# Reordering the late x operands of the Strassen stage: operands 9 and 10 exchanged, with the matching ring slots, waits, and ScalarE, VectorE and TensorE order

A Trainium2 kernel in raw Bass, reviewed for correctness before it was run.

## The reference

~~~python
import numpy as np
import jax
import jax.numpy as jnp
def _softmax(x, axis=-1):
    return jax.nn.softmax(x, axis=axis)
def _gelu(x):
    return jax.nn.gelu(x, approximate=True)
def _silu(x):
    return jax.nn.silu(x)
def _sigmoid(x):
    return jax.nn.sigmoid(x)
def _layernorm(x, axis=-1, eps=1e-05):
    m = jnp.mean(x, axis=axis, keepdims=True)
    v = jnp.var(x, axis=axis, keepdims=True)
    return (x - m) / jnp.sqrt(v + eps)
def _scatter_add(tgt, idx, src, axis=0):
    return tgt.at[idx].add(src)
def _segment_sum(src, seg, n):
    return jax.ops.segment_sum(src, seg, n)
kernel_name = 'mk_cond_resid_d4_seqx_r4_f276be'
def setup_inputs(seed: int=0):
    np.random.seed(seed)
    _w = jnp.asarray
    def _rec_inputs():
        import jax
        import jax.numpy as jnp
        _rk = jax.random.key(seed)
        x = -7.109e-05 + 0.9999 * jax.random.normal(jax.random.fold_in(_rk, 1), (32, 64, 1024), jnp.float32)
        _lenS = 64 - jax.random.randint(jax.random.fold_in(_rk, 7), (32,), 0, max(1, 64 // 4) + 1, jnp.int32)
        _lenS2 = 64 - jax.random.randint(jax.random.fold_in(_rk, 8), (32,), 0, max(1, 64 // 4) + 1, jnp.int32)
        itok_B_0_15 = jax.random.randint(jax.random.fold_in(_rk, 11), (32,), 0, 16, jnp.int32)
        itok_B_0_2 = jax.random.randint(jax.random.fold_in(_rk, 12), (32,), 0, 3, jnp.int32)
        itok_B_3_7 = jax.random.randint(jax.random.fold_in(_rk, 13), (32,), 3, 8, jnp.int32)
        return (x, itok_B_0_15, itok_B_0_2, itok_B_3_7)
    x, itok_B_0_15, itok_B_0_2, itok_B_3_7 = _rec_inputs()
    def _L0_cond_setup():
        import jax, jax.numpy as jnp
        import numpy as np
        NUM_CONDITIONS = 16
        IN_CH = 64
        OUT_CH = 64
        B = 64
        T = 1024
        key = jax.random.key(seed)
        k_x, k_w, k_c = jax.random.split(key, 3)
        x = jax.random.normal(k_x, (B, IN_CH, T), dtype=jnp.float32)
        bound = float(np.sqrt(6.0 / IN_CH))
        weights = jax.random.uniform(k_w, (NUM_CONDITIONS, IN_CH, OUT_CH), dtype=jnp.float32, minval=-bound, maxval=bound)
        condition = jax.random.randint(k_c, (B,), 0, NUM_CONDITIONS, dtype=jnp.int64)
        return {'x': x, 'weights': weights, 'condition': condition}
    _L0_cond_all = _L0_cond_setup()
    _L0_cond_in = {k: v for k, v in _L0_cond_all.items() if k in ('weights',)}
    del _L0_cond_all
    def _L1_cond_setup():
        import jax, jax.numpy as jnp
        import numpy as np
        B, C, T = (64, 64, 1024)
        S, D = (16, 64)
        key = jax.random.key(seed)
        k1, k2, k3 = jax.random.split(key, 3)
        x = jax.random.normal(k1, (B, C, T), dtype=jnp.float32)
        condition = jax.random.randint(k2, (B,), 0, S, dtype=jnp.int64)
        bound = float(np.sqrt(6.0 / C))
        weights = jax.random.uniform(k3, (S, C, D), dtype=jnp.float32, minval=-bound, maxval=bound)
        return {'x': x, 'condition': condition, 'weights': weights}
    _L1_cond_all = _L1_cond_setup()
    _L1_cond_in = {k: v for k, v in _L1_cond_all.items() if k in ('weights',)}
    del _L1_cond_all
    def _L2_cond_setup():
        import jax, jax.numpy as jnp
        import numpy as np
        B, S, D_IN, D_OUT = (4, 512, 1024, 1024)
        R, NUM_LABELERS = (32, 5)
        LORA_SCALING = 16 / 32
        key = jax.random.key(seed)
        k1, k2, k3, k4, k5 = jax.random.split(key, 5)
        x = jax.random.normal(k1, (B, S, D_IN), dtype=jnp.float32)
        labeler_index = jax.random.randint(k2, (B,), 0, NUM_LABELERS, dtype=jnp.int64)
        W = jax.random.normal(k3, (D_OUT, D_IN), dtype=jnp.float32) * 0.02
        lora_A = jax.random.normal(k4, (NUM_LABELERS, D_IN, R), dtype=jnp.float32) * 0.02
        lora_B_w = jax.random.normal(k5, (D_OUT, R), dtype=jnp.float32) * 0.02
        return {'x': x, 'labeler_index': labeler_index, 'W': W, 'lora_A': lora_A, 'lora_B_w': lora_B_w}
    _L2_cond_all = _L2_cond_setup()
    _L2_cond_in = {k: v for k, v in _L2_cond_all.items() if k in ('W', 'lora_A', 'lora_B_w')}
    del _L2_cond_all
    def _L3_cond_setup():
        import jax, jax.numpy as jnp
        import numpy as np
        MAX_LORAS, OUT, IN = (8, 1024, 1024)
        B, S = (4, 512)
        key = jax.random.key(seed)
        k1, k2, k3 = jax.random.split(key, 3)
        x = jax.random.normal(k1, (B, S, IN), dtype=jnp.float32)
        weight = jax.random.normal(k2, (MAX_LORAS, OUT, IN), dtype=jnp.float32) * 0.02
        adapter_ids = jax.random.randint(k3, (B,), 0, MAX_LORAS, dtype=jnp.int32)
        return {'x': x, 'weight': weight, 'adapter_ids': adapter_ids}
    _L3_cond_all = _L3_cond_setup()
    _L3_cond_in = {k: v for k, v in _L3_cond_all.items() if k in ('weight',)}
    del _L3_cond_all
    return {'x': x, 'itok_B_0_15': itok_B_0_15, 'itok_B_0_2': itok_B_0_2, 'itok_B_3_7': itok_B_3_7, 'L0_cond_weights': _L0_cond_in['weights'], 'L1_cond_weights': _L1_cond_in['weights'], 'L2_cond_W': _L2_cond_in['W'], 'L2_cond_lora_A': _L2_cond_in['lora_A'], 'L2_cond_lora_B_w': _L2_cond_in['lora_B_w'], 'L3_cond_weight': _L3_cond_in['weight']}
def reference(x, itok_B_0_15, itok_B_0_2, itok_B_3_7, L0_cond_weights, L1_cond_weights, L2_cond_W, L2_cond_lora_A, L2_cond_lora_B_w, L3_cond_weight):
    import jax
    import jax.numpy as jnp
    def _L0_cond_ref(x, weights, condition):
        import jax, jax.numpy as jnp
        import numpy as np
        NUM_CONDITIONS = 16
        IN_CH = 64
        OUT_CH = 64
        B = 64
        T = 1024
        W = weights[condition]
        return jnp.einsum('bct,bcd->bdt', x, W)
    def _L1_cond_ref(x, condition, weights):
        import jax, jax.numpy as jnp
        import numpy as np
        B, C, T = (64, 64, 1024)
        S, D = (16, 64)
        W = weights[condition]
        return jnp.einsum('bct,bcd->bdt', x, W)
    def _L2_cond_ref(x, labeler_index, W, lora_A, lora_B_w):
        import jax, jax.numpy as jnp
        import numpy as np
        B, S, D_IN, D_OUT = (4, 512, 1024, 1024)
        R, NUM_LABELERS = (32, 5)
        LORA_SCALING = 16 / 32
        base = jnp.einsum('bsi,oi->bso', x, W)
        labelers_A = lora_A[labeler_index]
        low = jnp.einsum('bsi,bir->bsr', x, labelers_A)
        delta = jnp.einsum('bsr,or->bso', low, lora_B_w) * LORA_SCALING
        return base + delta
    def _L3_cond_ref(x, weight, adapter_ids):
        import jax, jax.numpy as jnp
        import numpy as np
        MAX_LORAS, OUT, IN = (8, 1024, 1024)
        B, S = (4, 512)
        w = weight[adapter_ids]
        return jnp.einsum('bsi,boi->bso', x, w)
    x = x + _L0_cond_ref(x, L0_cond_weights, itok_B_0_15)
    x = x + _L1_cond_ref(x, itok_B_0_15, L1_cond_weights)
    x = x + _L2_cond_ref(x, itok_B_0_2, L2_cond_W, L2_cond_lora_A, L2_cond_lora_B_w)
    x = x + _L3_cond_ref(x, L3_cond_weight, itok_B_3_7)
    return x
_drawn_inputs = setup_inputs
def setup_inputs(seed=0):
    import zlib
    import numpy as np
    out = dict(_drawn_inputs(seed))
    spreads = {}
    factors = {}
    for name, (base, spread) in spreads.items():
        noise = np.random.default_rng([zlib.crc32(name.encode()), seed]).standard_normal(out[name].shape)
        drawn = base * np.exp(spread * noise) if base else spread * noise
        out[name] = jnp.asarray(drawn.astype(out[name].dtype))
    for name, factor in factors.items():
        out[name] = (out[name] * factor).astype(out[name].dtype)
    return out
~~~

## The kernel before

This version passed the check below.

Parts that the change does not touch are left out, as marked.

~~~python
import contextlib
import functools
import itertools
import numpy as np
import concourse.bass as bass
from concourse import mybir
F32 = mybir.dt.float32
F32R = mybir.dt.float32r
I32 = mybir.dt.int32
ALU = mybir.AluOpType
ACT = mybir.ActivationFunctionType
AX = mybir.AxisListType
P = 128
B, T, D = 32, 64, 1024
NC_, NL, R, NA = 16, 5, 32, 8
KT = D // P
PAIRS = B // 2
CH = 4
CT = B * T // CH
CB = B // CH
CP = PAIRS // CH
OPERANDS = 6
SLOTS = B // 2 + NA // 2
SURE = B // 2
ENDS = SURE - 1
LOOK = 2
RAW = 4
SEL = 4
RING = 12
UNIT = 2 * D
HALF = KT // 2
WARM = 18
CELLS = 616
BATCH0, BATCH1, SINGLE = (0, 5), (5, 5), (10, 1)
LOAD_A, LOAD_B = (11, 1), (12, 1)
THIS = (13, 4)
PLACE_A, PLACE_B, NEXT_A = (17, 2), (19, 2), (21, 2)
NEXT_B = PLACE_A
MORE = (23, 1)
END_AT = 2
WORD = 24
N_SLOTS, N_ACTIVE, ADAPTER = 0, 1, 2
HEAD = 16
PLACES = (PLACE_A, NEXT_A, PLACE_B)
AHEAD = {PLACE_A: 0, NEXT_A: 1, PLACE_B: 2}
C_E, C_B, C_TRI, C_AHEAD, C_PUT, C_SLOT = 0, NA, NA + B, NA + 2 * B, NA + 2 * B + 3, NA + 2 * B + 6
C_SIZE = C_SLOT + 3
# ... lines 48 to 59 left out
def build(nc, xt, indices, w0t, w1, wt, lora_a, lora_b, w3t, plan_c, eye_c, out):
# ... lines 61 to 90 left out
    b_split = sb("b_split", [P, D], F32R, offset=stage_at + 4 * D)
    low = sb("low", [P, CT], F32, offset=st_at)
    a_tab = sb("a_tab", [P, NL, KT, 2, R], F32R, offset=aT_at)
    sel_at = aT_at + 4 * NL * KT * 2 * R
    a_sel = sb("a_sel", [P, SEL, KT, 2, 2, R], F32R, offset=sel_at)
    leaf_sel = sb("leaf_sel", [P, 6, 2, 2 * P], F32R, offset=sel_at)
    b_at = aT_at + 4 * (NL * KT * 2 * R + SEL * KT * 4 * R)
    b_diff = sb("b_diff", [P, CT], F32R, offset=b_at)
    low_split = sb("low_split", [P, 2, CT], F32R, offset=b_at + 4 * CT)
    assert b_at + 4 * 3 * CT <= ring_at
    tiles_of = lambda half: slice(HALF, KT) if half == 1 else slice(0, HALF)
    cols_of = lambda half: slice(D // 2, D) if half == 1 else slice(0, D // 2)
    chunk = lambda c: slice(CT * c, CT * (c + 1))
    four = lambda ap: ap.rearrange("p (k n) -> p k n", k=HALF)
    ring_f = sb("ring_f", [P, RING * UNIT], F32, offset=ring_at)
    def out_block(half, c):
        return xT[:, tiles_of(half), chunk(c)]
    w_slot = lambda w: (1, 0, 2, 1, 2, 1)[w]
    x_slot = lambda n: (3, 4, 5, 3, 4, 5, 3, 4, 5, 4, 3, 4, 5, 3)[n]
    hi_of = lambda q: four(ring[:, 2 * UNIT * q:2 * UNIT * q + UNIT])
    lo_of = lambda q: four(ring[:, 2 * UNIT * q + UNIT:2 * UNIT * (q + 1)])
    raw_of = lambda q: four(ring_f[:, 2 * UNIT * q + UNIT:2 * UNIT * (q + 1)])
    both_of = lambda q: ring[:, 2 * UNIT * q:2 * UNIT * (q + 1)].rearrange("p (t k n) -> p t k n", t=2, k=HALF)
    kw = four(raw[:, 0:2, :].rearrange("p a n -> p (a n)"))
    stg = four(raw[:, 2:4, :].rearrange("p a n -> p (a n)"))
    b_raw = raw[:, 0, :]
    b_less = raw[:, 1, 0:CT]
    leaf_b_raw = raw[:, 1, CT:CT + 2 * P]
    a_raw = raw[:, 2:4, :].rearrange("p a n -> p (a n)")[:, 0:NL * KT * R]
    w1t, w2t, keep, b11 = out_block(2, 2), out_block(2, 3), out_block(1, 3), out_block(1, 2)
    later = w2t
    kw_flat, stg_flat = (raw[:, n:n + 2, :].rearrange("p a n -> p (a n)") for n in (0, 2))
    s1_flat = ring_f[:, (2 * w_slot(4) + 1) * UNIT:(2 * w_slot(4) + 2) * UNIT]
    flat_block = lambda src, a, half: src[a:a + 1, 2 - half:3 - half].rearrange("a b p k n -> p (a b k n)")
    diagonal_of = lambda ap: ap.rearrange("p (k m n) -> p (k m) n", k=HALF, n=P)[:, 0:HALF * HALF:HALF + 1, :]
    eye4 = eye[:, 0:P].unsqueeze(1).to_broadcast([P, HALF, P])
    t4_of = lambda j: out_block(2, j)
    x10_raw = raw_of(1)
    a22 = raw_of(0)
    quarter = lambda o, i: a22[:, 2 * (i - 1):2 * i, 2 * P * (o - 1):2 * P * o]
    as_leaf_w = lambda ap: ap.rearrange("p (k n) -> p k n", k=2)
    first_unit = [as_leaf_w(ring[:, D // 2 * n:D // 2 * (n + 1)]) for n in range(4)]
    a22_r = four(ring[:, UNIT:2 * UNIT])
    quarter_r = lambda o, i: a22_r[:, 2 * (i - 1):2 * i, 2 * P * (o - 1):2 * P * o]
    LEAF_RAW = {"A11": (1, 1), "A12": (1, 2), "A21": (2, 1), "A22": (2, 2),
                "S1": (2, 2), "S2": (2, 2), "S3": (2, 1), "S4": (1, 2)}
    leaf_w_raw = lambda name: quarter(*LEAF_RAW[name])
    sel_part = lambda n: leaf_sel[:, n, :, :]
    leaf_w = {"A11": (sel_part(0), quarter_r(1, 1)), "S1": (sel_part(1), sel_part(2)), "A12": (sel_part(3), sel_part(4)),
              "S2": (sel_part(5), quarter_r(2, 2)), "S3": (first_unit[2], quarter_r(2, 1)),
              "S4": (first_unit[3], quarter_r(1, 2)), "A22": (first_unit[0], first_unit[1])}
    block4 = lambda i, j: t4_of(j - 1)[:, 2 * (i - 1):2 * i, :]
    leaf_x_raw = {"B11": block4(1, 1), "T1": block4(1, 1), "T3": block4(1, 2), "B21": block4(2, 1), "T4": block4(2, 1),
                  "B22": block4(2, 2), "T2": block4(2, 2)}
    LEAF_UNITS = {"B11": 10, "T1": 11, "B21": 6, "T3": 7, "T2": 8, "B22": 9, "T4": 2}
    x_parts = lambda u: [ring[:, UNIT * u + D * n:UNIT * u + D * (n + 1)].rearrange("p (k n) -> p k n", k=2) for n in range(2)]
    leaf_x = {name: x_parts(u) for name, u in LEAF_UNITS.items()}
    LEAF = (("L1", "A11", "B11"), ("L5", "S1", "T1"), ("L2", "A12", "B21"), ("L6", "S2", "T2"), ("L3", "S4", "B22"),
            ("L7", "S3", "T3"), ("L4", "A22", "T4"))
    nth = lambda order, name: order.index(name) + 1
    in_w_hi = functools.partial(nth, ("A22", "A12", "A11", "S1", "S3", "S2", "S4"))
# ... lines 152 to 156 left out
    ps = [nc.alloc_psum_tensor(f"ps{i}", [P, 2, 512], F32) for i in range(4)]
    ps_low = ps[2]
    l2_banks = [ps[i][:, j, :] for i in (0, 1, 3) for j in range(2)]
    NB = len(l2_banks)
    LEAF_AT = 4 * HALF
    def ps_l2(phase, j, o):
        return l2_banks[(HALF * (2 * phase + j) + o) % NB]
    ps_x, ps_y, ps_z = ([l2_banks[(LEAF_AT + 2 * n + o) % NB] for o in range(2)] for n in range(3))
# ... lines 165 to 174 left out
    END_COLS = (slice(0, 512), slice(512, 768), slice(768, D))
    def end_acc(p, part):
        return (acc(p)[:, 0, :], acc(p)[:, 1, 0:256], acc(1 - p)[:, 1, 256:512])[part]
    TAIL = (slice(768, 896), slice(896, D))
    def tail_ps(p, half):
        return (acc(p)[:, 1, 0:128], acc(1 - p)[:, 1, 0:128])[half]
    def end_ps(p, part):
        return (acc(1 - p)[:, 0, :], acc(p)[:, 0, 0:256])[part]
    events = []
    low_events = lambda c: [("low", c, n) for n in range(CP)]
    events += [("P1", 0, o) for o in range(HALF)] + [("P1", 1, 0), ("P1", 1, 1)] + low_events(0)
    events += [("C11", 0, o) for o in range(HALF)] + [("P1", 1, 2), ("P1", 1, 3)] + low_events(1)
    events += [("C11", 1, o) for o in range(HALF)]
    for j in range(2):
        events += [(name, j, o) for name in ("P6", "P7") for o in range(HALF)]
    events += [(name, 0, o) for name, _, _ in LEAF for o in range(2)]
    for j in range(2):
        events += low_events(2 + j)
        events += [(name, j, o) for name in ("C22", "C12") for o in range(HALF)]
    at_event = {e: n + 1 for n, e in enumerate(events)}
    x_last = [("low", 0, 3), ("low", 1, 3), ("C11", 0, 3), ("C11", 1, 3), ("P6", 0, 3), ("P7", 0, 3), ("P6", 1, 3), ("P7", 1, 3),
              ("C22", 0, 1), ("low", 2, 3), ("C12", 0, 3), ("C22", 1, 1), ("low", 3, 3), ("C12", 1, 3)]
    x_before = lambda n: {8: ("L5", 0, 1), 9: ("L3", 0, 1), 10: ("L7", 0, 1), 11: x_last[9], 12: x_last[8],
                          13: x_last[10]}.get(n) or x_last[n - 3]
    w_last = [("P1", 1, 3), ("C11", 1, 3), ("P6", 1, 3), ("P7", 1, 3), ("C22", 1, 1), ("C12", 1, 3)]
    w_before = lambda w: max(v for v in range(w) if w_slot(v) == w_slot(w))
    IN_STG = ("a", "B12_0", "B11_1", "B11_0", "B11_1 again")
    in_stg = lambda name: 16 * (IN_STG.index(name) + 1)
    sem = {}
    def s(name):
        if name not in sem:
            sem[name] = nc.alloc_semaphore(name)
        return sem[name]
    def wait_l2(eng, event):
        eng.wait_ge(s("l2"), at_event[event])
    def x3_split(slot, k, start, n):
        at_slot = 2 * P * (slot % 2) + start
        return aT[:, 0, k, at_slot:at_slot + n]
    def r_tile(h):
        return aT[:, 1, 2 * h:2 * h + 2, :].rearrange("p k n -> p (k n)")
    tab = aT[:, 1, HALF:KT, :].rearrange("p k (c n) -> p (k c) n", n=P)
    def in_two(ap):
# ... lines 217 to 225 left out
    def slot_word(eng, slot):
        return eng.value_load(plan[0:1, HEAD + slot:HEAD + slot + 1], min_val=0, max_val=2 ** WORD - 1)
    def get(word, field):
        return (word >> field[0]) & (2 ** field[1] - 1)
    def batches(word):
# ... lines 231 to 248 left out
    with nc.Block() as block:
        @block.sync
        def _(sp):
            block_of = lambda src, a, half: src[a:a + 1, 2 - half:3 - half].rearrange("a b p k n -> p (a b k) n")
            x_block = lambda half, c: block_of(xt, c, half)
            w_block = lambda out_half, in_half: block_of(wt, 2 - out_half, in_half)
            def load_x(n, half, c):
                if n >= 3:
                    wait_l2(sp, x_before(n))
                sp.dma_start(raw_of(x_slot(n)), x_block(half, c)).then_inc(s(f"x_in{n}"), 16)
            def load_w(w, out_half, in_half):
                if w >= 3:
                    wait_l2(sp, w_last[w_before(w)])
                sp.dma_start(raw_of(w_slot(w)), w_block(out_half, in_half)).then_inc(s(f"w_in{w}"), 16)
            def load_stg(half, c):
                sp.dma_start(stg, x_block(half, c)).then_inc(s("stg"), 16)
            def load_kw(src):
                sp.dma_start(kw, src).then_inc(s("kw"), 16)
            def load_keep(c):
                sp.dma_start(keep, x_block(2, c)).then_inc(s("keep"), 16)
            for k in range(HALF):
                one = slice(k, k + 1)
                sp.dma_start(raw_of(w_slot(0))[:, one, :], w_block(1, 1)[:, one, :]).then_inc(s(f"w_in0_{k}"), 16)
                if k:
                    sp.dma_start(raw_of(x_slot(0))[:, one, :], x_block(1, 0)[:, one, :]).then_inc(s(f"x_in0_{k}"), 16)
                if k == 1:
                    sp.dma_start(w1_s, w1).then_inc(s("w1"), 16)
                    sp.dma_start(w0_s, w0t).then_inc(s("w0"), 16)
            load_x(1, 1, 1)
            sp.dma_start(a_raw, lora_a).then_inc(s("stg"), 16)
            load_x(2, 2, 0)
            sp.dma_start(b_raw, lora_b).then_inc(s("kw"), 16)
            load_w(1, 1, 2)
            sp.dma_start(w1t, w_block(2, 1)).then_inc(s("w1t"), 16)
            sp.dma_start(w2t, w_block(1, 1)).then_inc(s("w2t"), 16)
            def load_later(half, c):
                sp.dma_start(later, x_block(half, c)).then_inc(s("later"), 16)
            sp.wait_ge(s("b_split"), 4)
            sp.wait_ge(s("leaf_b"), 3)
# ... lines 288 to 291 left out
            load_stg(1, 2)
            sp.dma_start(b11, x_block(1, 0)).then_inc(s("b11"), 16)
            sp.wait_ge(s("seed"), HALF)
            sp.dma_start(t4_of(0), x_block(2, 0)).then_inc(s("B21_0"), 16)
            wait_l2(sp, ("C11", 1, 3))
            sp.dma_start(a22, w_block(2, 2)).then_inc(s("a22"), 16)
            sp.wait_ge(s("x_lo"), HALF * 6)
            load_keep(3)
            sp.wait_ge(s("w_lo"), HALF * 4)
            load_later(1, 3)
            sp.wait_ge(s("T4"), 1)
            load_stg(1, 1)
            sp.wait_ge(s("T3"), 2)
            load_later(2, 1)
            sp.wait_ge(s("T4"), 2)
            sp.wait_ge(s("x_lo"), HALF * 7)
            load_stg(1, 0)
            load_w(4, 1, 1)
            wait_l2(sp, w_last[3])
            sp.dma_start(x10_raw, x_block(2, 2)).then_inc(s("x_in10"), 16)
            load_x(9, 1, 2)
            sp.wait_ge(s("x_lo"), HALF * 9)
            load_stg(1, 1)
            sp.wait_ge(s("w_lo"), HALF * 6)
            load_kw(x_block(2, 3))
            load_x(12, 1, 3)
            def load_adapter(n, t0):
                e = sp.value_load(plan[0:1, bass.ds(n + ADAPTER, 1)], min_val=0, max_val=NA - 1)
                for t in range(t0, t0 + HALF):
                    sp.wait_ge(s("w_lo"), n * KT + (t + WBASE - RAW + 1))
                    src = w3t[bass.ds(e, 1), t * P:(t + 1) * P, :].rearrange("a p (q n) -> p (a q) n", q=2)
                    sp.dma_start(adapter_raw(t), src).then_inc(s(f"raw{t % RAW}"), 16)
            def first_adapters(k, t0):
                e = head(sp, ADAPTER + k, 0, NA - 1)
                for t in range(t0, t0 + HALF):
                    if k == 0 and t < RAW:
                        sp.wait_ge(s("x_lo"), HALF * (12 if t < 2 else 14))
                    else:
                        sp.wait_ge(s("w_lo"), KT * k + t + WBASE - RAW + 1)
                    src = w3t[bass.ds(e, 1), t * P:(t + 1) * P, :].rearrange("a p (q n) -> p (a q) n", q=2)
                    sp.dma_start(adapter_raw(t), src).then_inc(s(f"raw{t % RAW}"), 16)
            def store(p, word, name, summed=False):
                rows, single = batches(word), get(word, SINGLE)
                with sp.If(single < 1):
# ... lines 336 to 398 left out
        def _(pool):
# ... lines 400 to 450 left out
            w_eyes(a22, "A22")
            pool.wait_ge(s("stg"), in_stg("B11_0"))
            pool.dma_start(stg_flat, flat_block(xt, 2, 1), accum_op=ALU.add).then_inc(s("T1"), 16)
            pool.wait_ge(s("w_in4"), 16)
            pool.dma_start(s1_flat, kw_flat, accum_op=ALU.add).then_inc(s("S1_sum"), 16)
# ... lines 456 to 458 left out
            pool.tensor_tensor(v, v, eye4, ALU.add).then_inc(s("S1"), 1)
            pool.wait_ge(s("stg"), in_stg("B11_1 again"))
            pool.dma_start(stg_flat, flat_block(xt, 3, 1), accum_op=ALU.add).then_inc(s("T1"), 16)
            pool.wait_ge(s("low_lo"), 2 * CH)
            pool.wait_ge(s("low_hi"), 5 * CH)
# ... lines 464 to 496 left out
        def _(act):
            act.dma_start(raw_of(x_slot(0))[:, 0, :], xt[0, 1, :, 0, :]).then_inc(s("x_in0_0"), 16)
            act.dma_start(eye[:, :], eye_c).then_inc(s("eye"), 16)
            act.dma_start(toks[:, :, :], indices).then_inc(s("toks"), 16)
# ... lines 501 to 505 left out
            def x_hi(n, src, ks=slice(0, HALF)):
                act.activation(hi_of(x_slot(n))[:, ks, :], src[:, ks, :], ACT.Copy).then_inc(s("x_hi"), ks.stop - ks.start)
            halves = (slice(0, 2), slice(2, HALF))
            def w_loaded(w):
                act.wait_ge(s(f"w_in{w}"), 16)
                for ks in halves:
                    w_hi(w, raw_of(w_slot(w)), ks)
            def x_loaded(n):
                act.wait_ge(s(f"x_in{n}"), 16)
                for ks in halves:
                    x_hi(n, raw_of(x_slot(n)), ks)
            def x_from(n, src, name, value):
                act.wait_ge(s(name), value)
                if src is not None:
                    wait_l2(act, x_before(n))
                for ks in halves:
                    x_hi(n, raw_of(x_slot(n)) if src is None else src, ks)
            def select(pair, leaf=None):
                if leaf:
                    wait_l2(act, leaf)
                elif pair >= SEL:
                    wait_l2(act, ("low", (pair - SEL) // CP, (pair - SEL) % CP))
                for h in range(2):
                    b = 2 * pair + h
# ... lines 530 to 536 left out
            def low_cols(c):
                wait_l2(act, ("low", c, CP - 1))
                act.activation(low[:, :].rearrange("p (j n) -> p j n", n=P), low_parts_of(1), ACT.Copy).then_inc(s("low_cols"), 1)
            def low_highs(c):
                j = c % 2
                act.wait_ge(s("low_sum"), c + 1)
                if c >= 2:
                    wait_l2(act, ("L4" if j == 0 else "L3", 0, 1))
                for h, src, dst, n in ((0, 0, 0, 2), (1, 2, 2, 1), (1, 2, 0, 2), (0, 0, 3, 1), (1, 2, 3, 1)):
                    act.activation(of_batch(low_split[R * dst:R * (dst + n), j, :], h),
                                   of_batch(low[R * src:R * (src + n), :], h), ACT.Copy).then_inc(s("low_hi"), 1)
            def copy_out(event, phase, j, dst, name, os=range(HALF)):
                for o in os:
                    wait_l2(act, (event, j, o))
                    act.activation(dst[:, o, :], ps_l2(phase, j, o), ACT.Copy).then_inc(s(name), 1)
            t1 = lambda j, os=range(HALF): copy_out("P1", 0, j, out_block(2, j), "t1", os)
            c11 = lambda j, os=range(HALF): copy_out("C11", 0, j, out_block(1, j), "c11", os)
            u2 = lambda j, os=range(HALF): copy_out("P6", 1, j, out_block(1, j + 2), "u2", os)
            u3 = lambda j, os=range(HALF): copy_out("P7", 1, j, out_block(2, j + 2), "u3", os)
            def seed(j, os):
                for o in os:
                    act.wait_ge(s("t1"), HALF * j + o + 1)
                    act.wait_ge(*bank_free(nth_bank(1, j, o)))
                    act.activation(ps_l2(1, j, o), out_block(2, j)[:, o, :], ACT.Copy).then_inc(s("seed"), 1)
            def leaf_w_hi(name):
                act.activation(leaf_w[name][0], leaf_w_raw(name), ACT.Copy).then_inc(s("leaf_w_hi"), 1)
# ... lines 563 to 588 left out
            act.wait_ge(s("w_in0_0"), 16)
            act.activation(hi_of(w_slot(0))[:, 0, P:], raw_of(w_slot(0))[:, 0, P:], ACT.Copy).then_inc(s("w_hi_off"), 1)
            act.wait_ge(s("A11"), 1)
            act.activation(hi_of(w_slot(0))[:, 0, 0:P], raw_of(w_slot(0))[:, 0, 0:P], ACT.Copy).then_inc(s("w_hi"), 1)
            for k in range(1, HALF):
                one = slice(k, k + 1)
# ... lines 595 to 599 left out
            x_loaded(1)
            act.wait_ge(s("stg"), in_stg("a"))
            act.activation(a_tab[:, :, :, 0, :].rearrange("p l k r -> p (l k) r"),
                           a_raw.rearrange("p (a r) -> p a r", r=R), ACT.Copy).then_inc(s("a_tab"), 1)
            x_loaded(2)
            act.wait_ge(s("mm"), 2)
            for e in range(2):
                rows = slice(T * e, T * (e + 1))
                act.activation(mix_tab_of(rows, e), by_parity(ps_low[rows, :, :])[:, :, :, e, :], ACT.Copy).then_inc(s("mix_tab"), 1)
            act.wait_ge(s("kw"), 16)
            act.activation(b_split[:, :], b_raw, ACT.Copy, scale=0.5).then_inc(s("b_split"), 1)
            w_loaded(1)
# ... lines 612 to 638 left out
            act.wait_ge(s("A22"), HALF)
            wait_l2(act, ("low", 1, 3))
            for name in ("A22", "A12", "A11"):
                leaf_w_hi(name)
# ... lines 643 to 655 left out
            u3(0, (3,))
            leaf_x_hi("B11", x_last[5])
            act.wait_ge(s("x_lo"), HALF * 8)
            u2(1, first_two)
            leaf_x_hi("T1", x_last[5], "T1")
            u2(1, last_two)
            leaf_x_hi("B21", x_last[6])
            leaf_x_hi("T3", x_last[6], "T3")
            act.wait_ge(s("T4"), 2)
            u3(1)
            leaf_x_hi("B22", x_last[7])
            leaf_seed()
            leaf_x_hi("T2", x_last[7], "T2")
            act.wait_ge(s("leaf_x"), in_leaf_x("lo T2"))
            leaf_out("L5", ps_z, out_block(2, 1)[:, 2:4, :], "R22")
            leaf_x_hi("T4", w_last[3], "T4")
            x_from(8, stg, "T1", 16)
            leaf_out("L6", ps_y, out_block(2, 1)[:, 0:2, :], "U2")
            w_from(4, None, "S1", 1)
            for pair in range(8, 12):
                select(pair, ("L6", 0, 1))
            x_from(10, x10_raw, "x_in10", 16)
            x_loaded(9)
            wait_l2(act, ("L4", 0, 1))
            w_from(5, kw, "S4", 16)
            low_out(2)
            for pair in range(12, 16):
                select(pair)
            x_from(11, stg, "T1", 32)
            x_loaded(12)
            x_from(13, kw, "kw", 48)
            low_out(3)
            def adapter_hi(t, dst, count8):
                act.wait_ge(s("a_eye"), count8 + (t + 1))
                act.activation(dst, adapter_raw(t), ACT.Copy).then_inc(s("w_hi"), 1)
            wait_l2(act, ("C22", 1, 1))
            for t in range(HALF):
                adapter_hi(t, in_two(unit(KT + t, 0)), 0)
            def slot_hi(i, word, tiles=(0, KT)):
                which = batches(word)
                ks = slice(*tiles)
                if i:
                    act.wait_ge(s("steps"), BEFORE3 + KT * (i - 1))
                for h in range(2):
                    act.activation(x3_split(i, ks, h * T, T), xT[:, ks, bass.ds(which[h] * T, T)], ACT.Copy).then_inc(s("s_hi"), 1)
            def rows_hi(p):
                for h in range(2):
# ... lines 703 to 797 left out
        def _(dve):
            as_f32 = lambda ap: ap.bitcast(F32)
            dve.wait_ge(s("x_in0_0"), 16)
            dve.tensor_copy(hi_of(x_slot(0))[:, 0, :], raw_of(x_slot(0))[:, 0, :]).then_inc(s("x_hi"), 1)
            dve.wait_ge(s("eye"), 16)
            def plus_eye(n):
# ... lines 804 to 813 left out
            def w_lo(w, src, ks=slice(0, HALF)):
                dve.wait_ge(s("w_hi"), HALF * w + ks.stop)
                q = w_slot(w)
                dve.tensor_tensor(lo_of(q)[:, ks, :], src[:, ks, :], as_f32(hi_of(q)[:, ks, :]), ALU.subtract)\
                   .then_inc(s("w_lo"), ks.stop - ks.start)
            def x_lo(n, src=None, ks=slice(0, HALF)):
                dve.wait_ge(s("x_hi"), HALF * n + ks.stop)
                q = x_slot(n)
                src = raw_of(q) if src is None else src
                dve.tensor_tensor(lo_of(q)[:, ks, :], src[:, ks, :], as_f32(hi_of(q)[:, ks, :]), ALU.subtract)\
                   .then_inc(s("x_lo"), ks.stop - ks.start)
            halves = (slice(0, 2), slice(2, HALF))
            def w_los(w, src):
                for ks in halves:
                    w_lo(w, src, ks)
            def x_los(n, src=None):
                for ks in halves:
                    x_lo(n, src, ks)
            def t3(j):
                dve.wait_ge(s("keep"), 16 * (j + 1))
                if j == 0:
                    dve.wait_ge(s("stg"), in_stg("B12_0"))
                else:
                    dve.wait_ge(s("later"), 16)
                dve.tensor_tensor(keep, keep, later if j else stg, ALU.add).then_inc(s("T3"), 1)
            def t2(j):
                dve.wait_ge(s("T3"), j + 1)
                if j == 0:
                    dve.wait_ge(s("b11"), 16)
                else:
                    dve.wait_ge(s("stg"), in_stg("B11_1"))
                dve.tensor_tensor(stg, stg if j else b11, keep, ALU.add).then_inc(s("T2"), 1)
            def t4(j):
                if j == 0:
# ... lines 848 to 851 left out
                dve.wait_ge(s("T2"), j + 1)
                dve.tensor_tensor(t4_of(j), later if j else t4_of(0), stg, ALU.add).then_inc(s("T4"), 1)
            def leaf_w_sum(name, a, b, op):
                dve.tensor_tensor(leaf_w_raw(name), a, b, op).then_inc(s("leaf_w"), 1)
# ... lines 856 to 891 left out
            def s2():
                dve.wait_ge(s("w1t"), 16)
                dve.wait_ge(s("w2t"), 16)
                dve.wait_ge(s("kw"), 32)
                dve.tensor_tensor(kw, w1t, kw, ALU.subtract).then_inc(s("S2"), 1)
                dve.wait_ge(s("S2"), 1)
                dve.tensor_tensor(kw, kw, w2t, ALU.subtract).then_inc(s("S2"), 1)
            def s3():
                dve.wait_ge(s("S2"), 2)
                dve.tensor_tensor(w2t, w2t, w1t, ALU.subtract).then_inc(s("S3"), 1)
            def add_out(event, phase, j, src, dst, name, os=range(HALF)):
                for o in os:
                    wait_l2(dve, (event, j, o))
                    dve.tensor_tensor(dst[:, o, :], ps_l2(phase, j, o), src[:, o, :], ALU.subtract).then_inc(s(name), 1)
            c22 = lambda j: add_out("C22", 2, j, out_block(2, j + 2), out_block(2, j + 2), "c22")
            c12 = lambda j: add_out("C12", 2, j, out_block(1, j + 2), out_block(1, j + 2), "c12")
# ... lines 908 to 920 left out
            def plan_steps():
# ... lines 922 to 1061 left out
                yield
            def take(n=None):
                for _ in itertools.islice(making, n):
                    pass
# ... lines 1066 to 1095 left out
            w_los(1, raw_of(w_slot(1)))
            dve.wait_ge(s("kw"), 16)
            dve.tensor_tensor(b_less, b_raw[:, cols_of(1)], b_raw[:, cols_of(2)], ALU.subtract).then_inc(s("b_less"), 1)
            dve.tensor_tensor(leaf_b_raw, b_raw[:, 0:2 * P], b_raw[:, 2 * P:4 * P], ALU.subtract).then_inc(s("leaf_b"), 1)
# ... lines 1100 to 1136 left out
            leaf_x_lo("B11")
            leaf_x_sum("T1", block4(1, 2), block4(1, 1), ALU.subtract, "lo B11")
            leaf_x_sum("T3", block4(2, 2), block4(1, 2), ALU.subtract, "T1")
            leaf_x_lo("T1")
            mix_twice()
            take(3)
            leaf_x_lo("B21")
            leaf_x_lo("T3")
            take(3)
            leaf_x_lo("B22")
            leaf_x_sum("T2", block4(2, 2), block4(1, 1), ALU.subtract, "lo B22")
            leaf_x_sum("T4", block4(2, 1), block4(2, 2), ALU.subtract, "T2")
            leaf_x_lo("T2")
            v11, v21, v12, v22 = (out_block(2, 2 + j)[:, 2 * q:2 * q + 2, :] for j in range(2) for q in range(2))
            r11, r21, r12, r22 = (out_block(2, j)[:, 2 * q:2 * q + 2, :] for j in range(2) for q in range(2))
            leaf_add(None, tiles2(r22), v22, r22, "V22", ("R22", 1))
            leaf_x_lo("T4")
            leaf_add("L2", ps_x, v11, r11, "R11", ("u3", 1))
            x_los(8, stg)
            w_los(4, raw_of(w_slot(4)))
            leaf_add("L7", ps_y, r22, r22, "U3", ("V22", 1))
            leaf_add(None, tiles2(r12), v12, r12, "V12", ("U2", 1))
            x_los(10, x10_raw)
            leaf_add("L4", ps_y, v21, r21, "R21")
            x_los(9)
            leaf_add("L3", ps_z, r12, r12, "R12", ("V12", 1))
            take()
            w_los(5, kw)
            low_parts(2)
            c22(0)
            x_los(11, stg)
            x_los(12)
            c12(0)
            x_los(13, kw)
            low_parts(3)
            c22(1)
            def adapter_lo(tiles, n, unit_of):
                for t in range(*tiles):
                    dve.wait_ge(s("w_hi"), n * KT + (WBASE + t + 1))
                    dve.tensor_tensor(in_two(unit_of(t, 1)), adapter_raw(t), as_f32(in_two(unit_of(t, 0))), ALU.subtract)\
                       .then_inc(s("w_lo"), 1)
            adapter_lo((0, HALF), 0, lambda t, part: unit(KT + t, part))
            c12(1)
            adapter_lo((HALF, KT), 0, lambda t, part: unit(t - HALF, part))
            dve.wait_ge(s("tab_hi"), 1)
            dve.tensor_tensor(tab[:, :, T:P], mix_tab.rearrange("p (c n) -> p c n", n=T), as_f32(tab[:, :, 0:T]), ALU.subtract)\
               .then_inc(s("tab_lo"), 1)
            n_slots = head(dve, N_SLOTS, SURE, SLOTS)
            def rows_lo(p, r_hi):
                for h in range(2):
# ... lines 1187 to 1245 left out
        def _(pe):
# ... lines 1247 to 1255 left out
            def leaf(nth, dst, start, ready=None, extra=()):
# ... lines 1257 to 1260 left out
                for o in range(2):
# ... lines 1262 to 1272 left out
                    last.then_inc(s("l2"), 1)
            def main(w, n, dst, o, start, stop, ks=range(HALF)):
                whole_wait = o == 0
                qw, qx = w_slot(w), x_slot(n)
                for k in ks:
                    if whole_wait:
                        pe.wait_ge(s("w_lo"), HALF * w + (k // 2 + 1) * 2)
                        pe.wait_ge(s("x_lo"), HALF * n + (k // 2 + 1) * 2)
                    cs = slice(P * o, P * (o + 1))
                    pe.matmul(dst, hi_of(qw)[:, k, cs], hi_of(qx)[:, k, :], start=start and k == 0, stop=False, skip_group_check=True)
# ... lines 1283 to 1286 left out
            def product(w, n, phase, j, start, stop, ready, os=range(HALF)):
                for o in os:
                    if start:
                        place_free(phase, j, o)
                    else:
                        pe.wait_ge(s(ready), HALF * j + o + 1)
                    main(w, n, ps_l2(phase, j, o), o, start, stop).then_inc(s("l2"), 1)
            def low_rank(c, upper, lower):
                if c:
                    pe.wait_ge(s("low_sum"), c)
                else:
                    pe.wait_ge(s("mix_tab"), 2)
                pe.wait_ge(s("x_lo"), HALF * (max(upper, lower) + 1))
                for j in range(CP):
                    pair = CP * c + j
# ... lines 1302 to 1317 left out
            def delta1(j, phase, o):
                return delta(b_split, D // 2 + P * o, j, ps_l2(phase, j, o)).then_inc(s("l2"), 1)
            def delta2(j, phase, o, stop=True):
                return delta(b_split, P * o, j, ps_l2(phase, j, o), stop).then_inc(s("l2"), 1)
            w, x = (hi_of(w_slot(0)), lo_of(w_slot(0))), (hi_of(x_slot(0)), lo_of(x_slot(0)))
            for k in range(HALF):
                for a, b in ((0, 0), (0, 1), (1, 0)):
# ... lines 1325 to 1331 left out
                    elif b:
                        pe.wait_ge(s("x_lo"), k + 1)
                    else:
                        pe.wait_ge(s("w_lo"), k + 1)
# ... lines 1336 to 1358 left out
                        delta1(j, 0, o - 1)
                delta1(j, 0, HALF - 1)
                if j == 0:
                    product(0, 1, 0, 1, True, True, None, (2, 3))
            for j in range(2):
                product(2, 4 + 2 * j, 1, j, False, True, "seed")
                product(3, 5 + 2 * j, 1, j, False, True, "u2")
            leaf(0, ps_x, True, lambda o: bank_free(LEAF_AT + o))
            leaf(1, ps_z, True, lambda o: bank_free(LEAF_AT + 4 + o), (b_split, 2 * P, 1))
            leaf(2, ps_x, False, lambda o: (s("leaf_seed"), o + 1), (b_split, 0, 0))
            leaf(3, ps_y, False, lambda o: (s("leaf_seed"), o + 1))
            leaf(4, ps_z, False, lambda o: (s("R22"), o + 1), (leaf_b, 0, 1))
            leaf(5, ps_y, False, lambda o: (s("U2"), o + 1))
            leaf(6, ps_y, False, lambda o: (s("U3"), o + 1), (b_split, 2 * P, 0))
            for j in range(2):
                for o in range(HALF):
                    place_free(2, j, o)
                    if o == 2:
                        low_rank(2 + j, 9 + 3 * j, 10 + 3 * j)
                    p5 = (4, 8 + 3 * j, ps_l2(2, j, o), o)
                    if o < HALF - 1:
                        main(*p5, True, False)
                main(*p5, True, False, (0, 1))
                low_ready(2 + j)
                delta2(j, 2, 0)
                main(*p5, False, False, (2, 3))
                for o in range(1, HALF):
                    delta2(j, 2, o)
                for o in range(HALF):
                    pe.wait_ge(s("c22"), HALF * j + o + 1)
                    last = main(5, 10 + 3 * j, ps_l2(2, j, o), o, False, False)
                    if j == 1:
                        last.then_inc(s("steps"), 1)
                    delta(b_diff, P * o, j, ps_l2(2, j, o)).then_inc(s("l2"), 1)
            def slot_record(i):
                return record(slot_word(pe, i))
            def record(word):
                return (pe.snap(get(word, THIS) * KT), [ring_place(pe, word, f) for f in (PLACE_A, PLACE_B)],
                        get(word, SINGLE))
            def products(i, mine, passes, tiles):
                count8, offs, _ = mine
                for k in range(*tiles):
                    if i == 0 and k == HALF:
                        pe.wait_ge(s("s_lo"), 4)
                    pe.wait_ge(s("w_lo"), count8 + (k + 1 + WBASE - KT))
                    off = offs[k // HALF] + (k % HALF) * UNIT
                    for j, (start, part) in enumerate(passes):
                        first_lo = len(passes) - 1 if start == P else 0
                        if i and k == 0 and start and j == first_lo:
# ... lines 1408 to 1414 left out
            PAIR, ALONE = ((0, 0), (0, 1), (P, 0)), ((T, 0), (T, 1))
# ... lines 1416 to 1422 left out
            def mix(p, single, st_count=None, lo_count=None):
# ... lines 1424 to 1434 left out
                with pe.Else():
                    mixed(0, mixed_ps[0], True, False)
                    mixed(1, mixed_ps[0], False, True).then_inc(s("mixed"), 1)
            def mix_last(p, part):
                pe.wait_ge(s("end_st"), 3)
# ... lines 1440 to 1540 left out
_OUT = (B, T, D)
def kernel(x, itok_B_0_15, itok_B_0_2, itok_B_3_7, L0_cond_weights, L1_cond_weights, L2_cond_W,
# ... lines 1543 to 1563 left out
    args = {n: nc.dram_tensor(n, a.shape, mybir.dt.from_np(a.dtype), kind="ExternalInput").ap() for n, a in arrays.items()}
    args["out"] = nc.dram_tensor("out", _OUT, F32, kind="ExternalOutput").ap()
# ... lines 1566 to 1568 left out
~~~

## The change

The two x operands of column chunk 2 are renumbered so that their numbers follow the order in which ScalarE makes their high parts. The VectorE low part of the first no longer has to wait for the high part of the second. The low part of weight operand 5 moves ahead of the last leaf sum. The remaining planning steps are spread over later gaps, and operand 11 is rounded before the last four selections. The arithmetic is meant to stay the same.

~~~diff
--- before.py
+++ after.py
@@ -105,9 +105,9 @@
     ring_f = sb("ring_f", [P, RING * UNIT], F32, offset=ring_at)
     def out_block(half, c):
         return xT[:, tiles_of(half), chunk(c)]
     w_slot = lambda w: (1, 0, 2, 1, 2, 1)[w]
-    x_slot = lambda n: (3, 4, 5, 3, 4, 5, 3, 4, 5, 4, 3, 4, 5, 3)[n]
+    x_slot = lambda n: (3, 4, 5, 3, 4, 5, 3, 4, 5, 3, 4, 4, 5, 3)[n]
     hi_of = lambda q: four(ring[:, 2 * UNIT * q:2 * UNIT * q + UNIT])
     lo_of = lambda q: four(ring[:, 2 * UNIT * q + UNIT:2 * UNIT * (q + 1)])
     raw_of = lambda q: four(ring_f[:, 2 * UNIT * q + UNIT:2 * UNIT * (q + 1)])
     both_of = lambda q: ring[:, 2 * UNIT * q:2 * UNIT * (q + 1)].rearrange("p (t k n) -> p t k n", t=2, k=HALF)
@@ -124,9 +124,9 @@
     flat_block = lambda src, a, half: src[a:a + 1, 2 - half:3 - half].rearrange("a b p k n -> p (a b k n)")
     diagonal_of = lambda ap: ap.rearrange("p (k m n) -> p (k m) n", k=HALF, n=P)[:, 0:HALF * HALF:HALF + 1, :]
     eye4 = eye[:, 0:P].unsqueeze(1).to_broadcast([P, HALF, P])
     t4_of = lambda j: out_block(2, j)
-    x10_raw = raw_of(1)
+    x9_raw = raw_of(1)
     a22 = raw_of(0)
     quarter = lambda o, i: a22[:, 2 * (i - 1):2 * i, 2 * P * (o - 1):2 * P * o]
     as_leaf_w = lambda ap: ap.rearrange("p (k n) -> p k n", k=2)
     first_unit = [as_leaf_w(ring[:, D // 2 * n:D // 2 * (n + 1)]) for n in range(4)]
@@ -192,11 +192,11 @@
         events += low_events(2 + j)
         events += [(name, j, o) for name in ("C22", "C12") for o in range(HALF)]
     at_event = {e: n + 1 for n, e in enumerate(events)}
     x_last = [("low", 0, 3), ("low", 1, 3), ("C11", 0, 3), ("C11", 1, 3), ("P6", 0, 3), ("P7", 0, 3), ("P6", 1, 3), ("P7", 1, 3),
-              ("C22", 0, 1), ("low", 2, 3), ("C12", 0, 3), ("C22", 1, 1), ("low", 3, 3), ("C12", 1, 3)]
-    x_before = lambda n: {8: ("L5", 0, 1), 9: ("L3", 0, 1), 10: ("L7", 0, 1), 11: x_last[9], 12: x_last[8],
-                          13: x_last[10]}.get(n) or x_last[n - 3]
+              ("C22", 0, 1), ("C12", 0, 3), ("low", 2, 3), ("C22", 1, 1), ("low", 3, 3), ("C12", 1, 3)]
+    x_before = lambda n: {8: ("L5", 0, 1), 9: ("L7", 0, 1), 10: ("L3", 0, 1), 11: x_last[10], 12: x_last[8],
+                          13: x_last[9]}.get(n) or x_last[n - 3]
     w_last = [("P1", 1, 3), ("C11", 1, 3), ("P6", 1, 3), ("P7", 1, 3), ("C22", 1, 1), ("C12", 1, 3)]
     w_before = lambda w: max(v for v in range(w) if w_slot(v) == w_slot(w))
     IN_STG = ("a", "B12_0", "B11_1", "B11_0", "B11_1 again")
     in_stg = lambda name: 16 * (IN_STG.index(name) + 1)
@@ -307,10 +307,10 @@
             sp.wait_ge(s("x_lo"), HALF * 7)
             load_stg(1, 0)
             load_w(4, 1, 1)
             wait_l2(sp, w_last[3])
-            sp.dma_start(x10_raw, x_block(2, 2)).then_inc(s("x_in10"), 16)
-            load_x(9, 1, 2)
+            sp.dma_start(x9_raw, x_block(2, 2)).then_inc(s("x_in9"), 16)
+            load_x(10, 1, 2)
             sp.wait_ge(s("x_lo"), HALF * 9)
             load_stg(1, 1)
             sp.wait_ge(s("w_lo"), HALF * 6)
             load_kw(x_block(2, 3))
@@ -673,16 +673,16 @@
             leaf_out("L6", ps_y, out_block(2, 1)[:, 0:2, :], "U2")
             w_from(4, None, "S1", 1)
             for pair in range(8, 12):
                 select(pair, ("L6", 0, 1))
-            x_from(10, x10_raw, "x_in10", 16)
-            x_loaded(9)
+            x_from(9, x9_raw, "x_in9", 16)
+            x_loaded(10)
             wait_l2(act, ("L4", 0, 1))
             w_from(5, kw, "S4", 16)
             low_out(2)
+            x_from(11, stg, "T1", 32)
             for pair in range(12, 16):
                 select(pair)
-            x_from(11, stg, "T1", 32)
             x_loaded(12)
             x_from(13, kw, "kw", 48)
             low_out(3)
             def adapter_hi(t, dst, count8):
@@ -1155,17 +1155,19 @@
             x_los(8, stg)
             w_los(4, raw_of(w_slot(4)))
             leaf_add("L7", ps_y, r22, r22, "U3", ("V22", 1))
             leaf_add(None, tiles2(r12), v12, r12, "V12", ("U2", 1))
-            x_los(10, x10_raw)
+            x_los(9, x9_raw)
+            x_los(10)
             leaf_add("L4", ps_y, v21, r21, "R21")
-            x_los(9)
+            dve.wait_ge(s("x_lo"), HALF * 10)
+            w_los(5, kw)
             leaf_add("L3", ps_z, r12, r12, "R12", ("V12", 1))
-            take()
-            w_los(5, kw)
             low_parts(2)
+            take(2)
             c22(0)
             x_los(11, stg)
+            take()
             x_los(12)
             c12(0)
             x_los(13, kw)
             low_parts(3)
@@ -1373,9 +1375,9 @@
             for j in range(2):
                 for o in range(HALF):
                     place_free(2, j, o)
                     if o == 2:
-                        low_rank(2 + j, 9 + 3 * j, 10 + 3 * j)
+                        low_rank(2 + j, 10 + 2 * j, 9 + 4 * j)
                     p5 = (4, 8 + 3 * j, ps_l2(2, j, o), o)
                     if o < HALF - 1:
                         main(*p5, True, False)
                 main(*p5, True, False, (0, 1))
@@ -1385,9 +1387,9 @@
                 for o in range(1, HALF):
                     delta2(j, 2, o)
                 for o in range(HALF):
                     pe.wait_ge(s("c22"), HALF * j + o + 1)
-                    last = main(5, 10 + 3 * j, ps_l2(2, j, o), o, False, False)
+                    last = main(5, 9 + 4 * j, ps_l2(2, j, o), o, False, False)
                     if j == 1:
                         last.then_inc(s("steps"), 1)
                     delta(b_diff, P * o, j, ps_l2(2, j, o)).then_inc(s("l2"), 1)
             def slot_record(i):
~~~

## The check

The check is the build for the chip, then a run in the instruction-level simulator with its race detector on. The run must end, and the outputs must be finite and agree with the reference within bounds. The ways it can end:

A. it passes
B. a data race: two accesses to the same memory (SBUF, PSUM or DRAM) that nothing orders, a PSUM bank conflict among them
C. a semaphore race: a wait that different increments can meet, or an increment or clear that is not ordered with a wait and can change what the wait sees
D. deadlock or hang: instructions wait on each other for ever, whether the build finds the cycle, the simulator stops, or the run times out
E. NaN or inf turns up in an output or on the way
F. wrong values: finite, but they differ from the reference by more than the check allows
G. a read of memory that was never written or still holds another tile's data, or an access out of bounds
H. the build refuses the kernel: no space, an operand or instruction that the hardware rules do not allow, or a check of the builder such as low-precision accumulation
I. the chip stops the program with an error

## The review, before the run

**Renumbering.** Operand 9 is now `x_block(2, 2)`, staged in `x9_raw`. Operand 10 is `x_block(1, 2)`.
- `low_rank(2 + j, 10 + 2 * j, 9 + 4 * j)` gives (10, 9) and (12, 13). That is upper half first, with 12 = `x_block(1, 3)` and 13 = `x_block(2, 3)`.
- `main(5, 9 + 4 * j, …)` gives 9 and 13, the lower halves as before.
- `p5` keeps 8 and 11.
- `x_in9` and `x_in10` are exchanged on both the DMA and the ScalarE side.

**Ring slots.**
- Operand 9 takes slot 3 (units 6 and 7, which held B21 and T3). The last reader is L7, and `x_before(9)` is L7.
- Operand 10 takes slot 4 (units 8 and 9, T2 and B22). L6 and then L3 read them, and `x_before(10)` is L3.
- Operand 11 reuses slot 4 after `x_last[10]` = low 2 3.
- Operand 13 reuses slot 3 after `x_last[9]` = C12 0 3. Operand 12 still follows operand 8.
- The final occupants of slots 3, 4 and 5 are 13, 11 and 12 as before, so the adapter stage inherits the same layout.

**Semaphore counts.**
- ScalarE raises `x_hi` to 36 with operand 8, 40 with 9, 44 with 10, 48 with 11, 52 with 12 and 56 with 13. `x_lo` on VectorE follows the same order.
- `x_los(9, x9_raw)` waits for 38 and 40, exactly its own halves. `x_los(10)` waits for 42 and 44.
- `low_rank` waits for 44 and 56.
- `sp.wait_ge(s("x_lo"), HALF * 9)` still means that operand 8 has left `stg`. The adapters' 48 and 56 still mean that 11 has left `stg` and 13 has left `kw`.

**Unit 3, the most delicate reuse.** `x9_raw` is `raw_of(1)`, the same bytes as `lo_of(w_slot(5))`, so `w_los(5, kw)` overwrites it.
- Its readers are the ScalarE high copy and the VectorE subtraction. `x_los(9)` waits for the first through `x_hi`.
- The second is covered by the new `dve.wait_ge(s("x_lo"), HALF * 10)`. The value 40 is reached only when the second half of operand 9 has completed.
- Unit 2 held leaf T4, and `wait_l2(act, ("L4", 0, 1))` still precedes the high copy of w5.

**Deadlock.**
- VectorE makes U3 before `x_los(9)`, so L4 can run. L3 and L7 depend on R22 and U2, which are made earlier.
- ScalarE's operands 9 and 10 need only L7, L3 and DMAs. w5 needs L4 and S4.
- R21 is made before `w_los(5)`, so C22 can take banks 0 and 1. R12 is needed only by chunk j = 1, on banks 2 and 3.
- `low_parts(2)` needs `low_rank(2)`, which needs R21 and `x_lo` 44; both precede it on VectorE.
- `x_from(11, stg, "T1", 32)` ahead of selections 12 to 15 needs T1 and low 2 3. Neither depends on those selections. `low_rank(3)` comes later.
- Sync issues `load_x(12)` before the adapter code reads the plan, so a later `take()` closes no cycle.

**In-place sums.** `c22(0)` overwrites v11 and v21, which `leaf_add` reads. Each C22 event follows `place_free` for all four places, and so follows R21. Removing `take()` from that gap exposes nothing there. Operand 11's low part over operand 10's is ordered through `x_lo` 44, low 2 3 and `x_hi`.

**Numerics.** The products, splits and accumulation order are the same. No shape or dtype changes.

**Least trusted place.** The split `take(2)` / `take()` now runs plan steps after `low_parts(2)`, `c22(0)` and `x_los(11)`. The body of `plan_steps` is not shown. If its scratch shared bytes with `low` or another late buffer with no wait between the uses, this could be a race or wrong values. No visible line on another engine needs the plan inside the moved window, and the visible code shows no such sharing.

Chances: A 86%, B 5%, C 1%, D 3%, E 0.5%, F 2.5%, G 1%, H 0.5%, I 0.5%.

Forecast: A

## The result

The version passed the check. It also gave the right result on a Trainium2 chip.

## An earlier try

An earlier version of this change failed with a data race:

~~~text
RaceCondition: Single-core race (core 0)
WRITE(ring_51) without proper synchronization with prior op READ(ring_f_69) which is DVE instruction #151, but this WRITE is only synchronized with DVE instructions through #148.
Prior Instruction I-11466 : DVE TensorTensor out=[dt.float32r@ring_51_set+14336:[[24576, 128], [1, 1024]]] in=[dt.float32@ring_f_69_set+6144:[[24576, 128], [1, 1024]], dt.float32@ring_51_set+12288:[[24576, 128], [1, 1024]]] op=AluOpType.subtract  update:S[x_lo]+=2
Current Instruction I-11478 : DVE TensorTensor out=[dt.float32r@ring_51_set+6144:[[24576, 128], [1, 1024]]] in=[dt.float32@raw_52_set:[[4096, 128], [1, 1024]], dt.float32@ring_51_set+4096:[[24576, 128], [1, 1024]]] op=AluOpType.subtract  update:S[w_lo]+=2
~~~

From that version to this one:

~~~diff
--- before.py
+++ after.py
@@ -1153,18 +1153,19 @@
             leaf_x_lo("T4")
             leaf_add("L2", ps_x, v11, r11, "R11", ("u3", 1))
             x_los(8, stg)
             w_los(4, raw_of(w_slot(4)))
             leaf_add("L7", ps_y, r22, r22, "U3", ("V22", 1))
             leaf_add(None, tiles2(r12), v12, r12, "V12", ("U2", 1))
             x_los(9, x9_raw)
             x_los(10)
             leaf_add("L4", ps_y, v21, r21, "R21")
+            dve.wait_ge(s("x_lo"), HALF * 10)
             w_los(5, kw)
             leaf_add("L3", ps_z, r12, r12, "R12", ("V12", 1))
             low_parts(2)
             take(2)
             c22(0)
             x_los(11, stg)
             take()
             x_los(12)
             c12(0)
~~~

## Which parts matter

Each of these was run through the same check:

- the change without its part at lines 109 to 109 (from `x_slot = lambda n: (3, 4, 5, 3, 4, 5, 3, 4, 5, 4, 3, 4, 5, 3)[n]`) of the kernel before: failed with a data race ("RaceCondition: Single-core race (core 0) / WRITE(ring_f_69) without proper synchronization with prior op READ(ring_51) which is PE instruction #557, but this WRITE is only synchronized with PE instructions through #548. The current op is SDMA packets on HWDGE queue of SP (qSPDynamicHW) engines 0,1,2,3,4,5,6,7,8,9,10,11,12,13,14,15 (#30 on engine 0). / Prior Instruction I-16235 :  PE Matmult out=[dt.float32@ps0_set+512:[[1024, 128], [1, 512]]] in=[dt.float32r@ring_51_set+14336:[[24576, 128], [1, 512]], dt.float32r@ring_51_set+2432:[[24576, 128], [1, 128]]")

## Why

The version passes because the reused ring units checked below keep an ordering edge to each earlier reader. The two failed runs show two of the edges that are needed.

**Unit 3: `x9_raw` under the low part of operand w5.**
- `w_slot(5)` is 1, so `lo_of(1)` and `raw_of(1)` are the same bytes. They start at element 3 × 2048 = 6144.
- VectorE reads them in `x_los(9, x9_raw)` and overwrites them in `w_los(5, kw)`. ScalarE's read is ordered through `x_hi`.
- VectorE's own read is ordered by `dve.wait_ge(s("x_lo"), HALF * 10)`. The count stands at 36 after operand 8. The halves of operand 9 bring it to 38 and 40, so the wait for 40 covers both reads.
- The earlier try lacked only this line. Its report names a read of `ring_f_69_set+6144` with output at 14336 = 7 × 2048, the low unit of slot 3. That is the first half of operand 9. The write at 6144, which updates `w_lo`, is the first half of w5's low part.
- Program order on one engine and the instructions in between did not count as ordering. The detector saw synchronization through #148, not #151.
- A wait for `HALF * 9` would already be met by operand 8 and would order nothing new (not run).

**Slots 3 and 4: table and release events must agree.**
- The leaf order is L1, L5, L2, L6, L3, L7, L4. Slot 3 holds T3 in unit 7, which L7 reads. Slot 4 holds T2 and B22, whose last reader is L3.
- The new table puts operand 9 in slot 3 and operand 10 in slot 4. `x_before` gives `9: ("L7", 0, 1), 10: ("L3", 0, 1)`, which matches.
- With the old table, `load_x(10, 1, 2)` would wait for L3 and then write slot 3's raw unit, which is unit 7. That run's report, a write by a DMA on SP's queue against a matmul's read, fits this place.
- Its prior matmul has the moving operand at 14336, the high part of T3. The stationary operand at 2432 is 384 elements into unit 1, in the low part of S3. The output is the second bank of `ps0`, so this is L7 with o = 1.

**The other users of the numbers.**
- Operand 11 takes slot 4 after `x_last[10]`, now low 2 3, the last user of operand 10. Operand 13 takes slot 3 after `x_last[9]`, now C12 0 3, the last user of operand 9.
- `low_rank(2 + j, 10 + 2 * j, 9 + 4 * j)` yields (10, 9) and (12, 13), upper half first. `main(5, 9 + 4 * j, …)` yields 9 and 13. Leaving `10 + 3 * j` there would read operand 10, the upper half of chunk 2, whose slot is released after low 2 3, so it would be wrong (not run).

**Unit 2.** ScalarE still has `wait_l2(act, ("L4", 0, 1))` before `w_from(5, kw, "S4", 16)`, so w5's high part cannot overwrite T4 while L4 reads it.

**Progress.** The new VectorE wait names increments from instructions earlier in the same stream. Those need `x_hi`, which ScalarE raises after L7. U2, which L7 needs, is issued on ScalarE before its copy of operand 9. U3, which L4 needs, is issued on VectorE before `x_los(9, x9_raw)`.

**What is not settled.** The bodies of `plan_steps` and `leaf_add` are left out. The pass shows that the split `take(2)` / `take()` is acceptable to the check, but no visible line shows why. Nor is it shown what ordered the same unit 3 reuse in the kernel before. The `take()` that stood before `w_los(5, kw)`, or another omitted wait, may have done it. No run isolates moving operand 11 ahead of the last selections.

## On a chip

This version also gave the right result on a Trainium2 chip, so its own outcome there is known, though one correct run does not cover every timing of the DMA queues and engines. Nothing shown says whether the earlier try would have gone wrong on the chip. The Trainium skill's VectorE page reports stale reads after same-engine writes without a semaphore, but it measures no write after a read, the kind of hazard in that try.

## The review in hindsight

The forecast was right. The step that decided it was the unit 3 paragraph. It saw that `x9_raw` is "the same bytes as `lo_of(w_slot(5))`", asked for both readers separately, and named the new wait, not VectorE program order, as protection for the second. It then counted: "The value 40 is reached only when the second half of operand 9 has completed." The earlier try, which differs by that one line, failed there.

The slot section was also confirmed. It paired operand 9 with L7 and operand 10 with L3, the pairing that the run without the new table broke.

The place named as least trusted was the split of `take`, whose plan steps are left out. The two failed runs concern other edges: the unit 3 wait and the agreement of `x_slot` with `x_before`. The review had already worked through both, so this did not affect the forecast.

## What to carry to other kernels

When work is moved on one engine, list the buffers whose read and later overwrite both lie on that engine, and find a semaphore wait that covers the read. The race detector did not accept queue order, nor the unrelated instructions in between. When operands are renumbered over shared slots, check the slot table and the release events as a pair: for each operand, name the last reader of the slot it enters and compare it with the event its load waits for. A table left at its old values can turn a correct wait into one that is too early.
